# First version of the whole LoRA-conditioned FFN plus RMS-norm FFN kernel: hand-written semaphores on five engines, hi/lo float32r splits, and aliased SBUF and PSUM buffers

A Trainium2 kernel in raw Bass, reviewed for correctness before it was run.

## The reference

~~~python
import numpy as np
import jax
import jax.numpy as jnp
def _softmax(x, axis=-1):
    return jax.nn.softmax(x, axis=axis)
def _gelu(x):
    return jax.nn.gelu(x, approximate=True)
def _silu(x):
    return jax.nn.silu(x)
def _sigmoid(x):
    return jax.nn.sigmoid(x)
def _layernorm(x, axis=-1, eps=1e-05):
    m = jnp.mean(x, axis=axis, keepdims=True)
    v = jnp.var(x, axis=axis, keepdims=True)
    return (x - m) / jnp.sqrt(v + eps)
def _scatter_add(tgt, idx, src, axis=0):
    return tgt.at[idx].add(src)
def _segment_sum(src, seg, n):
    return jax.ops.segment_sum(src, seg, n)
kernel_name = 'mk_adaln_ffn_d1_seqx_r8_bd1800'
def setup_inputs(seed: int=0):
    np.random.seed(seed)
    _w = jnp.asarray
    def _rec_inputs():
        import jax
        import jax.numpy as jnp
        _rk = jax.random.key(seed)
        x = 7.22e-05 + 1 * jax.random.normal(jax.random.fold_in(_rk, 1), (8, 128, 512), jnp.float32)
        _lenS = 128 - jax.random.randint(jax.random.fold_in(_rk, 7), (8,), 0, max(1, 128 // 4) + 1, jnp.int32)
        _lenS2 = 128 - jax.random.randint(jax.random.fold_in(_rk, 8), (8,), 0, max(1, 128 // 4) + 1, jnp.int32)
        itok_B_2_6 = jax.random.randint(jax.random.fold_in(_rk, 11), (8,), 2, 7, jnp.int32)
        return (x, itok_B_2_6)
    x, itok_B_2_6 = _rec_inputs()
    def _L0_cond_setup():
        import jax, jax.numpy as jnp
        import numpy as np
        B, N, H, F = (4, 64, 512, 1376)
        L, R, RANK = (1, 16, 16)
        SCALE = 0.5
        key = jax.random.key(seed)
        ks = jax.random.split(key, 12)
        nrm = lambda k, shape, fan: jax.random.normal(k, shape, jnp.float32) * fan ** (-0.5)
        inp = {'x': jax.random.normal(ks[0], (B, N, H), jnp.float32), 'W_gate': nrm(ks[1], (F, H), H), 'W_up': nrm(ks[2], (F, H), H), 'W_down': nrm(ks[3], (H, F), F), 'A_gate': nrm(ks[4], (L, R, RANK, H), H), 'B_gate': nrm(ks[5], (L, R, F, RANK), RANK), 'A_up': nrm(ks[6], (L, R, RANK, H), H), 'B_up': nrm(ks[7], (L, R, F, RANK), RANK), 'A_down': nrm(ks[8], (L, R, RANK, F), F), 'B_down': nrm(ks[9], (L, R, H, RANK), RANK), 'lora_indices': jax.random.randint(ks[10], (B,), 0, R), 'layer_idx': 0}
        return inp
    _L0_cond_all = _L0_cond_setup()
    _L0_cond_in = {k: v for k, v in _L0_cond_all.items() if k in ('W_gate', 'W_up', 'W_down', 'A_gate', 'B_gate', 'A_up', 'B_up', 'A_down', 'B_down')}
    del _L0_cond_all
    def _L0_ffn_setup():
        import jax, jax.numpy as jnp
        import numpy as np
        RMS_EPS = 1e-05
        key = jax.random.key(seed)
        k1, k2, k3, k4 = jax.random.split(key, 4)
        B, S, H, I = (1, 256, 512, 1792)
        x = jax.random.normal(k1, (B, S, H), dtype=jnp.float32)
        ln_w = jnp.ones((H,), dtype=jnp.float32)
        gate_w = jax.random.normal(k2, (I, H), dtype=jnp.float32) * 0.02
        up_w = jax.random.normal(k3, (I, H), dtype=jnp.float32) * 0.02
        down_w = jax.random.normal(k4, (H, I), dtype=jnp.float32) * 0.02
        return {'x': x, 'ln_w': ln_w, 'gate_w': gate_w, 'up_w': up_w, 'down_w': down_w}
    _L0_ffn_all = _L0_ffn_setup()
    _L0_ffn_in = {k: v for k, v in _L0_ffn_all.items() if k in ('ln_w', 'gate_w', 'up_w', 'down_w')}
    del _L0_ffn_all
    return {'x': x, 'itok_B_2_6': itok_B_2_6, 'L0_cond_W_gate': _L0_cond_in['W_gate'], 'L0_cond_W_up': _L0_cond_in['W_up'], 'L0_cond_W_down': _L0_cond_in['W_down'], 'L0_cond_A_gate': _L0_cond_in['A_gate'], 'L0_cond_B_gate': _L0_cond_in['B_gate'], 'L0_cond_A_up': _L0_cond_in['A_up'], 'L0_cond_B_up': _L0_cond_in['B_up'], 'L0_cond_A_down': _L0_cond_in['A_down'], 'L0_cond_B_down': _L0_cond_in['B_down'], 'L0_ffn_ln_w': _L0_ffn_in['ln_w'], 'L0_ffn_gate_w': _L0_ffn_in['gate_w'], 'L0_ffn_up_w': _L0_ffn_in['up_w'], 'L0_ffn_down_w': _L0_ffn_in['down_w']}
def reference(x, itok_B_2_6, L0_cond_W_gate, L0_cond_W_up, L0_cond_W_down, L0_cond_A_gate, L0_cond_B_gate, L0_cond_A_up, L0_cond_B_up, L0_cond_A_down, L0_cond_B_down, L0_ffn_ln_w, L0_ffn_gate_w, L0_ffn_up_w, L0_ffn_down_w):
    import jax
    import jax.numpy as jnp
    def _L0_cond_ref(x, W_gate, W_up, W_down, A_gate, B_gate, A_up, B_up, A_down, B_down, lora_indices, layer_idx):
        import jax, jax.numpy as jnp
        import numpy as np
        B, N, H, F = (4, 64, 512, 1376)
        L, R, RANK = (1, 16, 16)
        SCALE = 0.5
        def lora_add(base, inp, A, B):
            Ab = A[layer_idx][lora_indices]
            Bb = B[layer_idx][lora_indices]
            t = jnp.einsum('bri,bni->bnr', Ab, inp)
            return base + jnp.einsum('bor,bnr->bno', Bb, t) * SCALE
        gate = lora_add(jnp.einsum('bnh,fh->bnf', x, W_gate), x, A_gate, B_gate)
        up = lora_add(jnp.einsum('bnh,fh->bnf', x, W_up), x, A_up, B_up)
        act = jax.nn.silu(gate) * up
        down = lora_add(jnp.einsum('bnf,hf->bnh', act, W_down), act, A_down, B_down)
        return down
    def _L0_ffn_ref(x, ln_w, gate_w, up_w, down_w):
        import jax, jax.numpy as jnp
        import numpy as np
        RMS_EPS = 1e-05
        var = jnp.mean(jnp.square(x), axis=-1, keepdims=True)
        nx = x * jax.lax.rsqrt(var + RMS_EPS) * ln_w
        g = jnp.einsum('bsh,ih->bsi', nx, gate_w)
        u = jnp.einsum('bsh,ih->bsi', nx, up_w)
        return jnp.einsum('bsi,hi->bsh', jax.nn.silu(g) * u, down_w)
    x = x + _L0_ffn_ref(_L0_cond_ref(x, L0_cond_W_gate, L0_cond_W_up, L0_cond_W_down, L0_cond_A_gate, L0_cond_B_gate, L0_cond_A_up, L0_cond_B_up, L0_cond_A_down, L0_cond_B_down, itok_B_2_6, 0), L0_ffn_ln_w, L0_ffn_gate_w, L0_ffn_up_w, L0_ffn_down_w)
    return x
_drawn_inputs = setup_inputs
def setup_inputs(seed=0):
    import zlib
    import numpy as np
    out = dict(_drawn_inputs(seed))
    spreads = {'L0_ffn_ln_w': (1.0, 0.534)}
    factors = {}
    for name, (base, spread) in spreads.items():
        noise = np.random.default_rng([zlib.crc32(name.encode()), seed]).standard_normal(out[name].shape)
        drawn = base * np.exp(spread * noise) if base else spread * noise
        out[name] = jnp.asarray(drawn.astype(out[name].dtype))
    for name, factor in factors.items():
        out[name] = (out[name] * factor).astype(out[name].dtype)
    return out
~~~

## The kernel

A first version; none has passed the check yet.

The kernel runs the LoRA gate/up/down block, the RMS norm and the second gated FFN on one core for all 1024 tokens, then adds x. Every fp32 operand of the gate, up and down projections is split into a float32r high part (ScalarE) and a remainder (VectorE), and TensorE runs three passes to recover fp32 accuracy. Weights stream through double buffers while the per-user LoRA factors are gathered by index and stacked so that one 96-row matmul adds a pair's correction. Down projections work on 256-token pairs, and a pair's operand buffer `pb` is refilled tile by tile while the previous pair's matmuls finish.

~~~python
from contextlib import ExitStack
import concourse.bass as bass
from concourse import mybir
TOK, H, R, RANK, B = 1024, 512, 16, 16, 8
P = 128
KT = H // P
FC, FF = 11, 14
NT = FC + FF
PAIRS = B // 2
CH = 512
PT = 2 * P
KS = 96
NORM_EPS = 1e-5
LORA_SCALE = 0.5
AD_CUT = 6
def build(nc, xT_in, x_in, idx_in, wgu_in, wd_in, agu_in, bgu_in, ad_in, bd_in, lnw_in, out):
    f32, f32r, i32 = mybir.dt.float32, mybir.dt.float32r, mybir.dt.int32
    ALU, ACT = mybir.AluOpType, mybir.ActivationFunctionType
    ds = bass.ds
    ctx = ExitStack()
    with ctx:
        def sb(name, shape, dt, where=ctx):
            return where.enter_context(nc.sbuf_tensor(name, shape, dt))
        def sem(name):
            return ctx.enter_context(nc.semaphore(name))
        raw_gu = sb("raw_gu", [P, 2, 2, H], f32)
        raw_d = sb("raw_d", [P, 2, H], f32)
        wgu = sb("wgu", [P, 2, 2, 2, H], f32r)
        xT = sb("xT", [P, 2, KT, TOK], f32r)
        wd = sb("wd", [P, FF * 2 * H], f32r)
        pb = sb("pb", [P, FF * 2 * PT], f32r)
        tok = sb("tok", [P, 4, H], f32)
        silu = sb("silu", [P, 2, CH], f32)
        tadd = sb("tadd", [32, 2, PT], f32)
        tsum = sb("tsum", [32, 2, PT], f32)
        mask = sb("mask", [32, 2, PT], f32)
        ident = sb("ident", [P, P], f32)
        lnw = sb("lnw", [P, KT], f32)
        stat = sb("stat", [P, 8], f32)
        idx = sb("idx", [1, B], i32)
        with ExitStack() as early:
            act_c = sb("act_c", [P, FC * TOK], f32, early)
            ad = sb("ad", [P, FC, P], f32r, early)
            ad_raw = sb("ad_raw", [P, B, FC * RANK], f32, early)
        act_f = sb("act_f", [P, FF * TOK], f32)
        wd_t = wd[:, :].rearrange("p (t s h) -> p t s h", t=FF, s=2)
        pb_t = pb[:, :].rearrange("p (t s n) -> p t s n", t=FF, s=2)
        agu = wd[:, 9 * 2 * H:11 * 2 * H].rearrange("p (q k m) -> p q k m", q=PAIRS, k=KT)
        stack = wd[0:KS, 11 * 2 * H:13 * 2 * H].rearrange("p (y q g f) -> p y q g f", y=2, q=PAIRS, g=2)
        bd = wd[0:KS, 11 * 2 * H:13 * 2 * H].rearrange("p (q h) -> p q h", q=PAIRS)
        td = wd[0:KS, 13 * 2 * H:13 * 2 * H + PT]
        bgu = pb[:, 0:4 * FC * P].rearrange("p (s g f) -> p s g f", s=2, g=2)
        tgu01 = wd[0:KS, 13 * 2 * H:14 * 2 * H].rearrange("p (q g n) -> p q g n", q=2, g=2)
        tgu23 = pb[0:KS, 12 * 2 * PT:14 * 2 * PT].rearrange("p (q g n) -> p q g n", q=2, g=2)
        def tgu(q):
            return (tgu01 if q < 2 else tgu23)[:, q % 2]
        ad_hl = ad[:, :, :].rearrange("p t (s b r) -> p t s b r", s=2, b=4)
        agu_raw = act_c[:, 3 * TOK:4 * TOK].rearrange("p (b g k r) -> p b g k r", b=B, g=2, k=KT)
        bgu_raw = act_c[:, 4 * TOK:4 * TOK + 2 * FC * P].rearrange("p (g f) -> p g f", g=2)
        x_raw = act_c[:, 7 * TOK:11 * TOK].rearrange("p (k n) -> p k n", k=KT)
        bd_raw = tok[0:KS, :, :]
        bank = [ctx.enter_context(nc.psum_tensor(f"bank{i}", [P, CH], f32)) for i in range(8)]
        T_BANK = bank[4]
        Y_BANK = [bank[5], bank[2]]
        TR_BANK = [bank[6], bank[7]]
        Z_BANK = [bank[4], bank[5]]
        s_idx = sem("idx_loaded")
        s_lnw = sem("lnw_loaded")
        s_const = sem("consts_made")
        s_memset = sem("memset_done")
        s_x_ld = [[sem(f"x_loaded_{c}{k}") for k in range(KT)] for c in range(2)]
        s_w0_ld = [sem("gate0_loaded"), sem("up0_loaded")]
        s_w_ld = [sem("w_loaded_even"), sem("w_loaded_odd")]
        s_wd_ld = [sem("wd_loaded_even"), sem("wd_loaded_odd")]
        s_agu_ld, s_bgu_ld = sem("agu_loaded"), [sem("bgu_loaded_0"), sem("bgu_loaded_1")]
        s_ad_ld, s_bd_ld = sem("ad_loaded"), sem("bd_loaded")
        s_st_ld = [sem("stack_loaded_even"), sem("stack_loaded_odd")]
        s_hi = {n: sem(f"{n}_hi") for n in ("x", "w", "wd", "agu", "bgu", "ad", "bd", "act", "nx", "t")}
        s_split = {n: sem(f"{n}_split") for n in ("x", "w", "wd", "agu", "bgu", "ad", "bd", "act", "nx")}
        s_gate, s_up = sem("gate_ready"), sem("up_ready")
        s_silu, s_act = sem("silu_done"), sem("act_done")
        s_w_used = sem("w_used")
        s_t, s_tadd, s_tsum, s_tmask, s_tsplit = (sem(n) for n in (
            "t_ready", "tadd_done", "tsum_done", "tmask_done", "t_split"))
        s_pb_used = sem("act_pair_used")
        s_y = sem("y_ready")
        s_ss, s_var, s_std, s_inv = (sem(n) for n in ("squares_done", "var_done", "std_done", "inv_done"))
        s_newton = sem("newton_steps")
        s_y_taken = sem("y_taken")
        s_tr, s_nraw = sem("transposed"), sem("nraw_done")
        s_xr_ld, s_out = [sem("xrow_loaded_0"), sem("xrow_loaded_1")], [sem("out_stored_0"), sem("out_stored_1")]
        block = ctx.enter_context(nc.Block())
        def v32(ap):
            return ap.bitcast(f32)
        def w_loads(i, c):
            return i + (c + 1) // 2
        def wd_loads(i, c):
            return i + c // 2 + 1
        def over_tiles(eng, first, last, body):
            twos = (last - first + 1) // 2
            if twos > 1:
                with eng.Fori(0, twos) as i:
                    body(i, first)
                    body(i, first + 1)
                first += 2 * twos
            for c in range(first, last + 1):
                body(0, c)
        @block.sync
        def _(sp):
            def load_w(i, c):
                n = 2 * i + c
                if not (isinstance(n, int) and n < 2):
                    sp.wait_ge(s_split["w"], 2 * n - 2)
                sp.dma_start(raw_gu[:, c % 2, :, :], wgu_in[ds(n, 1), :, :].rearrange(
                    "o p (g f) -> (o p) g f", g=2)).then_inc(s_w_ld[c % 2], 16)
            def load_wd(i, c):
                n = 2 * i + c
                if not (isinstance(n, int) and n < 1):
                    sp.wait_ge(s_split["wd"], n)
                sp.dma_start(raw_d[:, c % 2, :], wd_in[ds(n, 1), :, :].rearrange(
                    "o p h -> (o p) h")).then_inc(s_wd_ld[c % 2], 16)
            def load_stack(i, c):
                n = 2 * i + c
                for rep, part in enumerate((0, 1, 0)):
                    for q in range(PAIRS):
                        sp.dma_start(v32(stack[32 * rep:32 * rep + 32, c % 2, q]),
                                     v32(bgu[32 * q:32 * q + 32, part, :, ds(n * P, P)])
                                     ).then_inc(s_st_ld[c % 2], 16)
            sp.dma_start(idx[:, :], idx_in[:, :]).then_inc(s_idx, 16)
            sp.dma_start(raw_gu[:, 0, 0, :], wgu_in[0, :, 0:H]).then_inc(s_w0_ld[0], 16)
            for k in range(KT):
                sp.dma_start(x_raw[:, k, 0:CH], xT_in[:, k, 0:CH]).then_inc(s_x_ld[0][k], 16)
            sp.dma_start(raw_gu[:, 0, 1, :], wgu_in[0, :, H:2 * H]).then_inc(s_w0_ld[1], 16)
            sp.dma_start(lnw[:, :], lnw_in[:, :]).then_inc(s_lnw, 16)
            sp.wait_ge(s_idx, 16)
            which = [sp.value_load(idx[0:1, b:b + 1], min_val=0, max_val=R - 1) for b in range(B)]
            for b in range(B):
                sp.dma_start(agu_raw[:, b], agu_in[ds(which[b], 1)].rearrange(
                    "o p (g k r) -> (o p) g k r", g=2, k=KT)).then_inc(s_agu_ld, 16)
            for part, (lo, hi) in enumerate(((0, 2 * P), (2 * P, FC * P))):
                if part == 1:
                    for k in range(KT):
                        sp.dma_start(x_raw[:, k, CH:TOK], xT_in[:, k, CH:TOK]).then_inc(s_x_ld[1][k], 16)
                    load_w(0, 1)
                for b in range(B):
                    sp.dma_start(bgu_raw[RANK * b:RANK * b + RANK, :, lo:hi],
                                 bgu_in[ds(which[b], 1), :, :, lo:hi].rearrange("o r g f -> (o r) g f")
                                 ).then_inc(s_bgu_ld[part], 16)
            sp.wait_ge(s_split["bgu"], 1)
            load_stack(0, 0)
            load_stack(0, 1)
            load_wd(0, 0)
            for b in range(B):
                sp.dma_start(ad_raw[:, b, :], ad_in[ds(which[b], 1)].rearrange("o p f -> (o p) f")
                             ).then_inc(s_ad_ld, 16)
            for rep in range(3):
                for b in range(B):
                    row = 32 * rep + RANK * (b % 2)
                    sp.dma_start(bd_raw[row:row + RANK, b // 2, :],
                                 bd_in[ds(which[b], 1)].rearrange("o r h -> (o r) h")).then_inc(s_bd_ld, 16)
            sp.wait_ge(s_split["bgu"], 2)
            def tile_a(i, c):
                load_w(i, c + 1)
                load_wd(i, c)
                sp.wait_ge(s_w_used, 2 * i + c)
                load_stack(i, c + 1)
            over_tiles(sp, 1, FC - 2, tile_a)
            load_w(0, FC)
            load_wd(0, FC - 1)
            def tile_d(i, c):
                load_w(i, c + 1)
                load_wd(i, c)
            over_tiles(sp, FC, NT - 2, tile_d)
            load_wd(0, NT - 1)
            for t in range(2):
                sp.wait_ge(s_y_taken, 8)
                sp.dma_start(tok[:, 2 + t, :], x_in[t * P:t * P + P, :]).then_inc(s_xr_ld[t], 16)
            def store(q, t):
                sp.wait_ge(s_y_taken, 2 * q + t + 9)
                sp.dma_start(out[ds(q * PT + t * P, P), :], tok[:, 2 + t, :]).then_inc(s_out[t], 16)
            with sp.Fori(0, PAIRS - 1) as q:
                for t in range(2):
                    store(q, t)
                    sp.wait_ge(s_out[t], 16 * q + 16)
                    sp.dma_start(tok[:, 2 + t, :], x_in[ds(q * PT + PT + t * P, P), :]).then_inc(s_xr_ld[t], 16)
            for t in range(2):
                store(PAIRS - 1, t)
            for t in range(2):
                sp.wait_ge(s_out[t], 16 * PAIRS)
        @block.gpsimd
        def _(pool):
            nc.gpsimd.memset(ident[:, :], 0.0).then_inc(s_memset, 1)
            nc.gpsimd.memset(mask[:, :, :], LORA_SCALE).then_inc(s_memset, 1)
            nc.gpsimd.memset(v32(ad[:, :, :]), 0.0).then_inc(s_const, 1)
            pool.wait_ge(s_memset, 2)
            nc.gpsimd.affine_select(out=ident[:, :], in_=ident[:, :], compare_op=ALU.not_equal, fill=1.0,
                                    base=0, pattern=[[-1, P]], channel_multiplier=1).then_inc(s_const, 1)
            nc.gpsimd.affine_select(out=mask[:, :, 0:P], in_=mask[:, :, 0:P], compare_op=ALU.is_ge, fill=0.0,
                                    base=RANK - 1, pattern=[[0, 2], [0, P]], channel_multiplier=-1
                                    ).then_inc(s_const, 1)
            nc.gpsimd.affine_select(out=mask[:, :, P:PT], in_=mask[:, :, P:PT], compare_op=ALU.is_ge, fill=0.0,
                                    base=-RANK, pattern=[[0, 2], [0, P]], channel_multiplier=1
                                    ).then_inc(s_const, 1)
        @block.scalar
        def _(a):
            def hi(name, out, raw):
                nc.scalar.activation(out, raw, ACT.Copy).then_inc(s_hi[name], 1)
            def hi_x(c):
                for k in range(KT):
                    a.wait_ge(s_x_ld[c][k], 16)
                    hi("x", xT[:, 0, k, c * CH:(c + 1) * CH], x_raw[:, k, c * CH:(c + 1) * CH])
            def hi_w(i, c):
                a.wait_ge(s_w_ld[c % 2], 16 * w_loads(i, c))
                if not (isinstance(i, int) and c < 2):
                    a.wait_ge(s_w_used, 2 * i + c - 1)
                for g in range(2):
                    hi("w", wgu[:, c % 2, g, 0, :], raw_gu[:, c % 2, g, :])
            def hi_wd(i, c, base):
                a.wait_ge(s_wd_ld[c % 2], 16 * wd_loads(i, c))
                hi("wd", wd[:, ds((2 * i + c - base) * 2 * H, H)], raw_d[:, c % 2, :])
            def do_silu(i, c, chunk):
                n = 2 * i + c
                a.wait_ge(s_gate, 2 * n + chunk + 1)
                if not (isinstance(n, int) and n < 1):
                    a.wait_ge(s_act, 2 * n - 2 + chunk + 1)
                nc.scalar.activation(silu[:, chunk, :], bank[2 * chunk][:, :], ACT.Silu).then_inc(s_silu, 1)
            def t_parts(m, banks):
                a.wait_ge(s_t, m + 1)
                for j, (src, row) in enumerate(banks):
                    ins = nc.scalar.activation(tadd[:, j, :], src[row:row + 32, 0:PT], ACT.Copy)
                ins.then_inc(s_tadd, 1)
            def act_pair(q, tiles, act, before):
                for ft in tiles:
                    if before is not None:
                        a.wait_ge(s_pb_used, before + ft + 1)
                    hi("act", pb_t[:, ft, 0, :], act[:, ds(q * PT + ft * TOK, PT)])
            def ad_pair(q, lo, n):
                for b in range(2):
                    ins = nc.scalar.activation(
                        ad_hl[:, lo:lo + n, 0, b, :],
                        ad_raw[:, ds(2 * q + b, 1), lo * RANK:(lo + n) * RANK].rearrange(
                            "p o (t r) -> p (o t) r", r=RANK), ACT.Copy)
                ins.then_inc(s_hi["ad"], 1)
            a.wait_ge(s_w0_ld[0], 16)
            hi("w", wgu[:, 0, 0, 0, :], raw_gu[:, 0, 0, :])
            hi_x(0)
            a.wait_ge(s_w0_ld[1], 16)
            hi("w", wgu[:, 0, 1, 0, :], raw_gu[:, 0, 1, :])
            a.wait_ge(s_agu_ld, 16 * B)
            agu_out = agu.rearrange("p q k (s g b r) -> p q k s g b r", s=2, g=2, b=2)
            agu_in4 = agu_raw.rearrange("p (q b) g k r -> p q b g k r", b=2)
            for g in range(2):
                for b in range(2):
                    hi("agu", agu_out[:, :, :, 0, g, b, :], agu_in4[:, :, b, g, :, :])
            a.wait_ge(s_bgu_ld[0], 16 * B)
            hi("bgu", bgu[:, 0, :, 0:2 * P], bgu_raw[:, :, 0:2 * P])
            hi_x(1)
            def t_gate_up(q):
                t_parts(q, [(bank[4 + q], 64), (bank[4 + q], 96)])
                a.wait_ge(s_tmask, q + 1)
                nc.scalar.activation(tgu(q)[0:32], tsum[:, :, :], ACT.Copy).then_inc(s_hi["t"], 1)
            t_gate_up(0)
            t_gate_up(1)
            hi_w(0, 1)
            a.wait_ge(s_bgu_ld[1], 16 * B)
            hi("bgu", bgu[:, 0, :, 2 * P:FC * P], bgu_raw[:, :, 2 * P:FC * P])
            t_gate_up(2)
            t_gate_up(3)
            hi_wd(0, 0, 0)
            do_silu(0, 0, 0)
            do_silu(0, 0, 1)
            def tile(i, c, base):
                hi_w(i, c + 1)
                hi_wd(i, c, base)
                do_silu(i, c, 0)
                do_silu(i, c, 1)
            over_tiles(a, 1, FC - 2, lambda i, c: tile(i, c, 0))
            hi_w(0, FC)
            hi_wd(0, FC - 1, 0)
            do_silu(0, FC - 1, 0)
            for y in range(2):
                a.wait_ge(s_st_ld[y], 16 * 12 * (FC // 2 + 1 - y))
            a.wait_ge(s_ad_ld, 16 * B)
            a.wait_ge(s_const, 4)
            ad_pair(0, 0, AD_CUT)
            ad_pair(0, AD_CUT, FC - AD_CUT)
            a.wait_ge(s_act, 2 * FC - 1)
            act_pair(0, range(FC), act_c, None)
            do_silu(0, FC - 1, 1)
            a.wait_ge(s_bd_ld, 16 * 3 * B)
            a.wait_ge(s_w_used, FC)
            hi("bd", bd, bd_raw)
            def norm(q, t):
                m = 2 * q + t
                a.wait_ge(s_y, m + 1)
                nc.scalar.activation(silu[:, 0, :], Y_BANK[t][:, :], ACT.Square,
                                     accum_out=stat[:, 0:1]).then_inc(s_ss, 1)
                a.wait_ge(s_var, m + 1)
                nc.scalar.activation(stat[:, 2:3], stat[:, 1:2], ACT.Sqrt).then_inc(s_std, 1)
            def hi_nx(q, t):
                m = 2 * q + t
                a.wait_ge(s_nraw, m + 1)
                hi("nx", xT[:, 0, :, ds(m * P, P)], silu[:, 1, :].rearrange("p (k n) -> p k n", k=KT))
            def pair_b(q, last):
                t_parts(PAIRS + q, [(T_BANK, 64)])
                a.wait_ge(s_tmask, PAIRS + q + 1)
                nc.scalar.activation(td[0:32], tsum[:, 0, :], ACT.Copy).then_inc(s_hi["t"], 1)
                if not last:
                    act_pair(q + 1, range(0, AD_CUT), act_c, q * FC)
                    ad_pair(q + 1, 0, AD_CUT)
                norm(q, 0)
                if not last:
                    act_pair(q + 1, range(AD_CUT, FC), act_c, q * FC)
                    ad_pair(q + 1, AD_CUT, FC - AD_CUT)
                hi_nx(q, 0)
                norm(q, 1)
                hi_nx(q, 1)
            with a.Fori(0, PAIRS - 1) as q:
                pair_b(q, False)
            pair_b(PAIRS - 1, True)
            over_tiles(a, FC, NT - 2, lambda i, c: tile(i, c, FC))
            hi_wd(0, NT - 1, FC)
            do_silu(0, NT - 1, 0)
            a.wait_ge(s_act, 2 * NT - 1)
            act_pair(0, range(FF), act_f, None)
            do_silu(0, NT - 1, 1)
            a.wait_ge(s_act, 2 * NT)
            with a.Fori(1, PAIRS) as q:
                act_pair(q, range(FF), act_f, PAIRS * FC + (q - 1) * FF)
        @block.vector
        def _(v):
            def sub(out, raw, part):
                return nc.vector.tensor_tensor(out, raw, v32(part), ALU.subtract)
            def lo(name, count, out, raw, part):
                v.wait_ge(s_hi[name], count)
                sub(out, raw, part).then_inc(s_split[name], 1)
            def lo_x(c):
                for k in range(KT):
                    cols = slice(c * CH, (c + 1) * CH)
                    lo("x", KT * c + k + 1, xT[:, 1, k, cols], x_raw[:, k, cols], xT[:, 0, k, cols])
            def lo_w(i, c, g):
                lo("w", 4 * i + 2 * c + g + 1, wgu[:, c % 2, g, 1, :], raw_gu[:, c % 2, g, :],
                   wgu[:, c % 2, g, 0, :])
            def lo_wd(i, c, base):
                n = 2 * i + c
                at = (n - base) * 2 * H
                lo("wd", n + 1, wd[:, ds(at + H, H)], raw_d[:, c % 2, :], wd[:, ds(at, H)])
            def do_act(i, c, chunk, act, base):
                n = 2 * i + c
                v.wait_ge(s_up, 2 * n + chunk + 1)
                v.wait_ge(s_silu, 2 * n + chunk + 1)
                nc.vector.tensor_tensor(act[:, ds((n - base) * TOK + chunk * CH, CH)], silu[:, chunk, :],
                                        bank[2 * chunk + 1][:, :], ALU.mult).then_inc(s_act, 1)
            def t_whole(m, banks, out):
                k = len(banks)
                v.wait_ge(s_tadd, m + 1)
                for j, (src, row) in enumerate(banks):
                    ins = nc.vector.tensor_tensor(tsum[:, j, :], src[row:row + 32, 0:PT], tadd[:, j, :], ALU.add)
                ins.then_inc(s_tsum, 1)
                v.wait_ge(s_tsum, m + 1)
                nc.vector.tensor_tensor(tsum[:, 0:k, :], tsum[:, 0:k, :], mask[:, 0:k, :], ALU.mult
                                        ).then_inc(s_tmask, 1)
                v.wait_ge(s_hi["t"], m + 1)
                whole = tsum[:, :, :] if k == 2 else tsum[:, 0, :]
                nc.vector.tensor_copy(out[32:64], v32(out[0:32]))
                sub(out[64:96], whole, out[0:32]).then_inc(s_tsplit, 1)
            def act_pair(q, tiles, act, count):
                for ft in tiles:
                    lo("act", count + ft + 1, pb_t[:, ft, 1, :], act[:, ds(q * PT + ft * TOK, PT)],
                       pb_t[:, ft, 0, :])
            def ad_pair(q, lo_t, n, count):
                v.wait_ge(s_hi["ad"], count)
                for b in range(2):
                    ins = sub(ad_hl[:, lo_t:lo_t + n, 1, b, :],
                              ad_raw[:, ds(2 * q + b, 1), lo_t * RANK:(lo_t + n) * RANK].rearrange(
                                  "p o (t r) -> p (o t) r", r=RANK), ad_hl[:, lo_t:lo_t + n, 0, b, :])
                ins.then_inc(s_split["ad"], 1)
            lo_w(0, 0, 0)
            lo_x(0)
            lo_w(0, 0, 1)
            agu_out = agu.rearrange("p q k (s g b r) -> p q k s g b r", s=2, g=2, b=2)
            agu_in4 = agu_raw.rearrange("p (q b) g k r -> p q b g k r", b=2)
            for g in range(2):
                for b in range(2):
                    lo("agu", 2 * g + b + 1, agu_out[:, :, :, 1, g, b, :], agu_in4[:, :, b, g, :, :],
                       agu_out[:, :, :, 0, g, b, :])
            lo("bgu", 1, bgu[:, 1, :, 0:2 * P], bgu_raw[:, :, 0:2 * P], bgu[:, 0, :, 0:2 * P])
            lo_x(1)
            v.wait_ge(s_const, 4)
            def t_gate_up(q):
                t_whole(q, [(bank[4 + q], 0), (bank[4 + q], 32)], tgu(q))
            t_gate_up(0)
            t_gate_up(1)
            lo_w(0, 1, 0)
            lo_w(0, 1, 1)
            lo("bgu", 2, bgu[:, 1, :, 2 * P:FC * P], bgu_raw[:, :, 2 * P:FC * P], bgu[:, 0, :, 2 * P:FC * P])
            t_gate_up(2)
            t_gate_up(3)
            lo_wd(0, 0, 0)
            do_act(0, 0, 0, act_c, 0)
            do_act(0, 0, 1, act_c, 0)
            def tile(i, c, act, base):
                lo_w(i, c + 1, 0)
                lo_w(i, c + 1, 1)
                lo_wd(i, c, base)
                do_act(i, c, 0, act, base)
                do_act(i, c, 1, act, base)
            over_tiles(v, 1, FC - 2, lambda i, c: tile(i, c, act_c, 0))
            lo_w(0, FC, 0)
            lo_w(0, FC, 1)
            lo_wd(0, FC - 1, 0)
            do_act(0, FC - 1, 0, act_c, 0)
            ad_pair(0, 0, AD_CUT, 1)
            ad_pair(0, AD_CUT, FC - AD_CUT, 2)
            act_pair(0, range(FC), act_c, 0)
            do_act(0, FC - 1, 1, act_c, 0)
            lo("bd", 1, bd[32:64], bd_raw[32:64], bd[32:64])
            v.wait_ge(s_lnw, 16)
            def norm(q, t):
                m = 2 * q + t
                v.wait_ge(s_ss, m + 1)
                nc.vector.tensor_scalar(stat[:, 1:2], stat[:, 0:1], 1.0 / H, NORM_EPS, ALU.mult, ALU.add
                                        ).then_inc(s_var, 1)
                v.wait_ge(s_std, m + 1)
                nc.vector.reciprocal(stat[:, 3:4], stat[:, 2:3]).then_inc(s_inv, 1)
                v.wait_ge(s_inv, m + 1)
                steps = [
                    lambda: nc.vector.tensor_scalar(stat[:, 4:5], stat[:, 3:4], stat[:, 3:4], stat[:, 1:2],
                                                    ALU.mult, ALU.mult),
                    lambda: nc.vector.tensor_scalar(stat[:, 5:6], stat[:, 4:5], -0.5, 1.5, ALU.mult, ALU.add),
                    lambda: nc.vector.tensor_tensor(stat[:, 6:7], stat[:, 3:4], stat[:, 5:6], ALU.mult),
                ]
                for k, step in enumerate(steps):
                    step().then_inc(s_newton, 1)
                    v.wait_ge(s_newton, 3 * m + k + 1)
                nc.vector.tensor_scalar(tok[:, t, :], Y_BANK[t][:, :], stat[:, 6:7], None, ALU.mult
                                        ).then_inc(s_y_taken, 1)
            def lo_nx(q, t):
                m = 2 * q + t
                raw = silu[:, 1, :].rearrange("p (k n) -> p k n", k=KT)
                v.wait_ge(s_tr, m + 1)
                nc.vector.tensor_tensor(raw, TR_BANK[t][:, :].rearrange("p (k n) -> p k n", k=KT),
                                        lnw[:, :].unsqueeze(2).to_broadcast([P, KT, P]), ALU.mult
                                        ).then_inc(s_nraw, 1)
                lo("nx", m + 1, xT[:, 1, :, ds(m * P, P)], raw, xT[:, 0, :, ds(m * P, P)])
            def pair_b(q, last):
                t_whole(PAIRS + q, [(T_BANK, 0)], td)
                if not last:
                    act_pair(q + 1, range(0, AD_CUT), act_c, (q + 1) * FC)
                    ad_pair(q + 1, 0, AD_CUT, 2 * q + 3)
                norm(q, 0)
                if not last:
                    act_pair(q + 1, range(AD_CUT, FC), act_c, (q + 1) * FC)
                    ad_pair(q + 1, AD_CUT, FC - AD_CUT, 2 * q + 4)
                lo_nx(q, 0)
                norm(q, 1)
                lo_nx(q, 1)
            with v.Fori(0, PAIRS - 1) as q:
                pair_b(q, False)
            pair_b(PAIRS - 1, True)
            over_tiles(v, FC, NT - 2, lambda i, c: tile(i, c, act_f, FC))
            lo_wd(0, NT - 1, FC)
            do_act(0, NT - 1, 0, act_f, FC)
            act_pair(0, range(FF), act_f, PAIRS * FC)
            do_act(0, NT - 1, 1, act_f, FC)
            def add_x(q, t):
                v.wait_ge(s_xr_ld[t], 16 * q + 16)
                v.wait_ge(s_y, 2 * q + t + 9)
                nc.vector.tensor_tensor(tok[:, 2 + t, :], tok[:, 2 + t, :], Z_BANK[t][:, :], ALU.add
                                        ).then_inc(s_y_taken, 1)
            with v.Fori(0, PAIRS - 1) as q:
                add_x(q, 0)
                act_pair(q + 1, range(FF), act_f, PAIRS * FC + (q + 1) * FF)
                add_x(q, 1)
            add_x(PAIRS - 1, 0)
            add_x(PAIRS - 1, 1)
        @block.tensor
        def _(pe):
            mm = nc.tensor.matmul
            PASSES = ((0, 0), (0, 1), (1, 0))
            def project(par, g, chunk, lora, first=None):
                for k in range(KT):
                    if first is not None:
                        pe.wait_ge(s_split["x"], first + k)
                    for s, r in PASSES:
                        last = k == KT - 1 and s == 1 and not lora
                        ins = mm(bank[2 * chunk + g][:, :], wgu[:, par, g, s, k * P:(k + 1) * P],
                                 xT[:, r, k, chunk * CH:(chunk + 1) * CH],
                                 start=(k == 0 and s == 0 and r == 0), stop=last)
                return ins
            def lora_gu(par, g, chunk):
                for q in (2 * chunk, 2 * chunk + 1):
                    half = (q % 2) * PT
                    ins = mm(bank[2 * chunk + g][:, half:half + PT], stack[:, par, q, g, :], tgu(q)[:, g, :],
                             start=False, stop=True)
                ins.then_inc((s_gate, s_up)[g], 1)
                return ins
            def t_gate_up(q):
                for k in range(KT):
                    for r in range(2):
                        ins = mm(bank[4 + q][:, 0:PT], agu[:, q, k, :], xT[:, r, k, q * PT:(q + 1) * PT],
                                 start=(k == 0 and r == 0), stop=(k == KT - 1 and r == 1))
                ins.then_inc(s_t, 1)
            pe.wait_ge(s_split["w"], 1)
            project(0, 0, 0, True, first=1)
            pe.wait_ge(s_split["w"], 2)
            project(0, 1, 0, True)
            pe.wait_ge(s_split["agu"], 4)
            t_gate_up(0)
            t_gate_up(1)
            project(0, 0, 1, True, first=KT + 1)
            t_gate_up(2)
            t_gate_up(3)
            pe.wait_ge(s_st_ld[0], 16 * 12)
            pe.wait_ge(s_tsplit, 2)
            lora_gu(0, 0, 0)
            lora_gu(0, 1, 0)
            project(0, 1, 1, True)
            pe.wait_ge(s_tsplit, 4)
            lora_gu(0, 0, 1)
            lora_gu(0, 1, 1)
            pe.sem_inc(s_w_used, 1)
            def tile(i, c, lora, between=None):
                n = 2 * i + c
                for chunk in range(2):
                    for g in range(2):
                        if chunk == 0:
                            pe.wait_ge(s_split["w"], 2 * n + g + 1)
                            if lora and g == 0:
                                pe.wait_ge(s_st_ld[c % 2], 16 * 12 * wd_loads(i, c))
                        pe.wait_ge((s_silu, s_act)[g], 2 * n - 2 + chunk + 1)
                        ins = project(c % 2, g, chunk, lora)
                        if lora:
                            ins = lora_gu(c % 2, g, chunk)
                        else:
                            ins.then_inc((s_gate, s_up)[g], 1)
                    if between and chunk == 0:
                        between()
                return ins
            def tile_used(i, c, lora):
                tile(i, c, lora)
                pe.sem_inc(s_w_used, 1)
            over_tiles(pe, 1, FC - 1, lambda i, c: tile_used(i, c, True))
            def down(bank_y, ft, t):
                for s, r in ((0, 0), (0, 1), (1, 0)):
                    ins = mm(bank_y[:, :], pb_t[:, ft, s, t * P:(t + 1) * P], wd_t[:, ft, r, :],
                             start=(ft == 0 and s == 0 and r == 0), stop=False)
                return ins
            def lora_down(q, t):
                mm(Y_BANK[t][:, :], td[:, t * P:(t + 1) * P], bd[:, ds(q, 1), :].rearrange("p o h -> p (o h)"),
                   start=False, stop=True).then_inc(s_y, 1)
            def transposes(q, t):
                pe.wait_ge(s_y_taken, 2 * q + t + 1)
                for k in range(KT):
                    ins = nc.tensor.transpose(TR_BANK[t][:, k * P:(k + 1) * P], tok[:, t, k * P:(k + 1) * P],
                                              ident[:, :])
                ins.then_inc(s_tr, 1)
            def pair_b(q, first):
                if not first:
                    pe.wait_ge(s_y_taken, 2 * q - 1)
                for ft in range(FC):
                    pe.wait_ge(s_split["act"], q * FC + ft + 1)
                    if ft in (0, AD_CUT):
                        pe.wait_ge(s_split["ad"], 2 * q + 1 + (ft > 0))
                    for r in range(2):
                        ins = mm(T_BANK[:, 0:PT], ad[:, ft, :], pb_t[:, ft, r, :],
                                 start=(ft == 0 and r == 0), stop=(ft == FC - 1 and r == 1))
                    if ft == FC - 1:
                        ins.then_inc(s_t, 1)
                    down(Y_BANK[0], ft, 0)
                    if ft == 5 and not first:
                        transposes(q - 1, 1)
                if first:
                    pe.wait_ge(s_silu, 2 * FC)
                for ft in range(FC):
                    down(Y_BANK[1], ft, 1).then_inc(s_pb_used, 1)
                    if ft == 4:
                        if first:
                            pe.wait_ge(s_split["bd"], 1)
                        pe.wait_ge(s_tsplit, PAIRS + q + 1)
                        lora_down(q, 0)
                transposes(q, 0)
                lora_down(q, 1)
            pe.wait_ge(s_split["wd"], FC)
            pe.wait_ge(s_const, 4)
            pair_b(0, True)
            with pe.Fori(1, PAIRS) as q:
                pair_b(q, False)
            def second_half():
                transposes(PAIRS - 1, 1)
                pe.wait_ge(s_split["nx"], 8)
            pe.wait_ge(s_split["nx"], 4)
            tile(0, FC, False, second_half)
            pe.sem_inc(s_w_used, 1)
            over_tiles(pe, FC + 1, NT - 1, lambda i, c: tile_used(i, c, False))
            pe.wait_ge(s_split["wd"], NT)
            with pe.Fori(0, PAIRS) as q:
                for t in range(2):
                    pe.wait_ge(s_y_taken, 2 * q + t + 7)
                    for ft in range(FF):
                        if t == 0:
                            pe.wait_ge(s_split["act"], PAIRS * FC + q * FF + ft + 1)
                        for s, r in PASSES:
                            ins = mm(Z_BANK[t][:, :], pb_t[:, ft, s, t * P:(t + 1) * P], wd_t[:, ft, r, :],
                                     start=(ft == 0 and s == 0 and r == 0), stop=(ft == FF - 1 and s == 1))
                        if ft == FF - 1:
                            ins.then_inc(s_y, 1)
                        elif t == 1:
                            ins.then_inc(s_pb_used, 1)
def kernel(**inputs):
    import numpy as np
    import concourse.bacc as bacc
    from concourse.bass_utils import run_bass_kernel_spmd
    def arr(name):
        return np.asarray(inputs[name])
    def pad_rows(w, rows):
        return np.concatenate([w, np.zeros((rows - w.shape[0],) + w.shape[1:], w.dtype)], 0)
    def gate_up(gate, up, tiles):
        both = np.stack([pad_rows(gate, tiles * P), pad_rows(up, tiles * P)])
        return both.reshape(2, tiles, P, KT, P).transpose(1, 4, 0, 3, 2).reshape(tiles, P, 2 * H)
    def down(w, tiles):
        return pad_rows(w.T, tiles * P).reshape(tiles, P, H)
    x = arr("x").reshape(TOK, H)
    a_gu = np.stack([arr("L0_cond_A_gate")[0], arr("L0_cond_A_up")[0]])
    b_gu = np.stack([arr("L0_cond_B_gate")[0], arr("L0_cond_B_up")[0]])
    b_gu = np.concatenate([b_gu, np.zeros((2, R, FC * P - b_gu.shape[2], RANK), b_gu.dtype)], 2)
    a_d = arr("L0_cond_A_down")[0]
    a_d = np.concatenate([a_d, np.zeros((R, RANK, FC * P - a_d.shape[2]), a_d.dtype)], 2)
    feeds = {
        "xT_in": x.T.reshape(KT, P, TOK).transpose(1, 0, 2),
        "x_in": x,
        "idx_in": arr("itok_B_2_6").reshape(1, B),
        "wgu_in": np.concatenate([gate_up(arr("L0_cond_W_gate"), arr("L0_cond_W_up"), FC),
                                  gate_up(arr("L0_ffn_gate_w"), arr("L0_ffn_up_w"), FF)], 0),
        "wd_in": np.concatenate([down(arr("L0_cond_W_down"), FC), down(arr("L0_ffn_down_w"), FF)], 0),
        "agu_in": a_gu.reshape(2, R, RANK, KT, P).transpose(1, 4, 0, 3, 2).reshape(R, P, 2 * KT * RANK),
        "bgu_in": b_gu.transpose(1, 3, 0, 2),
        "ad_in": a_d.reshape(R, RANK, FC, P).transpose(0, 3, 2, 1).reshape(R, P, FC * RANK),
        "bd_in": arr("L0_cond_B_down")[0].transpose(0, 2, 1),
        "lnw_in": arr("L0_ffn_ln_w").reshape(KT, P).T,
    }
    feeds = {k: np.ascontiguousarray(v) for k, v in feeds.items()}
    nc = bacc.Bacc("TRN2", target_bir_lowering=False, num_devices=1, dynamic_dma_scratch_size=1024)
    args = [nc.dram_tensor(k, v.shape, mybir.dt.from_np(v.dtype), kind="ExternalInput").ap()
            for k, v in feeds.items()]
    out = nc.dram_tensor("out", (TOK, H), mybir.dt.float32, kind="ExternalOutput").ap()
    build(nc, *args, out)
    r = run_bass_kernel_spmd(nc, [feeds], core_ids=[0])
    return r.results[0]["out"].reshape(B, P, H)
~~~

## The check

The check is the build for the chip, then a run in the instruction-level simulator with its race detector on. The run must end, and the outputs must be finite and agree with the reference within bounds. The ways it can end:

A. it passes
B. a data race: two accesses to the same memory (SBUF, PSUM or DRAM) that nothing orders, a PSUM bank conflict among them
C. a semaphore race: a wait that different increments can meet, or an increment or clear that is not ordered with a wait and can change what the wait sees
D. deadlock or hang: instructions wait on each other for ever, whether the build finds the cycle, the simulator stops, or the run times out
E. NaN or inf turns up in an output or on the way
F. wrong values: finite, but they differ from the reference by more than the check allows
G. a read of memory that was never written or still holds another tile's data, or an access out of bounds
H. the build refuses the kernel: no space, an operand or instruction that the hardware rules do not allow, or a check of the builder such as low-precision accumulation
I. the chip stops the program with an error

## The review, before the run

**Space.** The permanent SBUF tensors take about 166.5 KB per partition. With `act_c`, `ad` and `ad_raw` the total is about 222.8 KB, and with `act_f` in their place about 223.8 KB. That fits in 224 KiB with the 1024-byte scratch. PSUM uses eight banks of 2 KiB.

**Aliases in `wd` and `pb`.**
- `agu` is overwritten by `hi_wd` tiles 9 and 10, long after `t_gate_up(3)` was consumed.
- `bgu` lies under `pb_t` tiles 0–10. ScalarE first waits for 6 and 5 stack loads by parity, which matches tiles 0..10.
- `tgu23` starts at element 6144, past the 5632 that the first `act_pair` writes.
- `bd` replaces `stack` after `a.wait_ge(s_w_used, FC)`.
- For ScalarE's reads, `act_f` over `act_c` is ordered by `s_hi["act"]`.

**Weight stream.** `load_w` waits for `2n-2` splits, so the earlier user of that parity is finished. `w_loads` and `wd_loads` give the right counts for the peeled and looped tiles (in `w_loads`, n=12 gives 6, n=13 gives 7). Loads sharing one semaphore are either waited for in full or never in flight together.

**Gate/up banks.** PE waits `2n-2+chunk+1` on `s_silu` or `s_act`, which is exactly the previous tile's reader. The `silu` buffer has the matching `s_act` wait.

**Cond down phase.** `s_t`, `s_tmask` and `s_tsplit` count 4+4. `s_split["ad"]` reaches 2 per pair. `s_y_taken >= 2q-1` frees `Y_BANK[0]`, and `transposes(q-1, 1)` frees `Y_BANK[1]`. `td` is in place before PE's wait at `ft == 4`, so there is no cycle.

**Norm.** Each `stat` column has a same-engine or cross-engine wait. `tok` reuse is covered by `s_tr`, and `TR_BANK` reuse by `s_y_taken`.

**`pe.sem_inc(s_w_used, 1)`.** This is a standalone increment after the tile's last matmul. The Trainium skill's PSUM page says a sequencer-only increment can fire while earlier matmuls are still in flight. The last up-projection's reads of `wgu` and `stack` depend on it. If the race detector models this, it would report a race early. This is a real secondary risk.

**`s_pb_used`, the place that deserves the least trust.** In the cond phase, `down(Y_BANK[1], ft, 1).then_inc(s_pb_used, 1)` runs 11 times for each of 4 pairs, giving 44. ScalarE's waits there agree.

In the last phase ScalarE calls `act_pair(q, range(FF), act_f, PAIRS * FC + (q - 1) * FF)`. It therefore waits for `44 + 14(q-1) + ft + 1`, expecting 14 increments per pair. PE does this:

`if ft == FF - 1: ins.then_inc(s_y, 1)`
`elif t == 1: ins.then_inc(s_pb_used, 1)`

The last tile increments only `s_y`, so a pair gives 13. After q=0 the semaphore stands at 57.

For q=1, ScalarE refills tiles 0..12 on values 45..57. At `ft = 13` it waits for 58. VectorE's `lo("act", ...)` for that tile waits for `s_hi["act"]` at 44+14+14 = 72, which stays at 71.

PE in q=1, t=0 consumes tiles 0..12, then waits at `ft = 13` for `s_split["act"]` at 72. The next `s_pb_used` increments are in q=1, t=1, behind that wait.

ScalarE waits for PE, PE for VectorE, and VectorE for ScalarE. SP is left in `store(0, 1)` waiting for `s_y_taken` at 10, because `add_x(0, 1)` follows the blocked `act_pair`. No other code increments `s_pb_used`, so nothing breaks the cycle.

**Numerics and layout.** The `PASSES` order, the 96-row hi/hi/lo against hi/lo/hi stacking, the mask (rows 0–15 for the first user, 16–31 for the second) and the zero padding of 1376 to 1408 are all consistent. Only the output rows after the first 128 are never reached.

**Build.** Remaining doubts are bitcast f32 writes into float32r tensors and register-valued waits and slices. Neither is visibly illegal.

Chances: A 2%, B 16%, C 3%, D 66%, E 1%, F 2%, G 2%, H 7%, I 1%.

Forecast: D.

## The result

The version failed with a data race.

~~~text
RaceCondition: Single-core race (core 0)
WRITE(tsum) without proper synchronization with prior op READ(tsum) which is DVE instruction #20, but this WRITE is only synchronized with DVE instructions through #18.
Prior Instruction I-1385 : DVE TensorTensor out=[dt.float32r@wd_set+930816:[[14336, 32], [1, 512]]] in=[dt.float32@tsum_set:[[512, 32], [1, 512]], dt.float32@wd_set+13312:[[14336, 32], [1, 512]]] op=AluOpType.subtract  update:S[t_split]++1
Current Instruction I-1387 : DVE TensorTensor wait:S[tadd_done]>=2 out=[dt.float32@tsum_set:[[512, 32], [1, 256]]] in=[dt.float32@bank5_set:[[512, 32], [1, 256]], dt.float32@tadd_set:[[512, 32], [1, 256]]] op=AluOpType.add 
~~~

## The repair

A later version passed the same check. Against the failing version:

~~~diff
--- before.py
+++ after.py
@@ -79,7 +79,6 @@
         s_split = {n: sem(f"{n}_split") for n in ("x", "w", "wd", "agu", "bgu", "ad", "bd", "act", "nx")}
         s_gate, s_up = sem("gate_ready"), sem("up_ready")
         s_silu, s_act = sem("silu_done"), sem("act_done")
-        s_w_used = sem("w_used")
         s_t, s_tadd, s_tsum, s_tmask, s_tsplit = (sem(n) for n in (
             "t_ready", "tadd_done", "tsum_done", "tmask_done", "t_split"))
         s_pb_used = sem("act_pair_used")
@@ -162,7 +161,7 @@
             def tile_a(i, c):
                 load_w(i, c + 1)
                 load_wd(i, c)
-                sp.wait_ge(s_w_used, 2 * i + c)
+                sp.wait_ge(s_up, 4 * i + 2 * c)
                 load_stack(i, c + 1)
             over_tiles(sp, 1, FC - 2, tile_a)
             load_w(0, FC)
@@ -212,7 +211,7 @@
             def hi_w(i, c):
                 a.wait_ge(s_w_ld[c % 2], 16 * w_loads(i, c))
                 if not (isinstance(i, int) and c < 2):
-                    a.wait_ge(s_w_used, 2 * i + c - 1)
+                    a.wait_ge(s_up, 4 * i + 2 * c - 2)
                 for g in range(2):
                     hi("w", wgu[:, c % 2, g, 0, :], raw_gu[:, c % 2, g, :])
             def hi_wd(i, c, base):
@@ -231,7 +230,9 @@
                 ins.then_inc(s_tadd, 1)
             def act_pair(q, tiles, act, before):
                 for ft in tiles:
-                    if before is not None:
+                    if before is not None and ft == FF - 1:
+                        a.wait_ge(s_y, 2 * q + 8)
+                    elif before is not None:
                         a.wait_ge(s_pb_used, before + ft + 1)
                     hi("act", pb_t[:, ft, 0, :], act[:, ds(q * PT + ft * TOK, PT)])
             def ad_pair(q, lo, n):
@@ -288,7 +289,7 @@
             act_pair(0, range(FC), act_c, None)
             do_silu(0, FC - 1, 1)
             a.wait_ge(s_bd_ld, 16 * 3 * B)
-            a.wait_ge(s_w_used, FC)
+            a.wait_ge(s_up, 2 * FC)
             hi("bd", bd, bd_raw)
             def norm(q, t):
                 m = 2 * q + t
@@ -326,7 +327,7 @@
             do_silu(0, NT - 1, 1)
             a.wait_ge(s_act, 2 * NT)
             with a.Fori(1, PAIRS) as q:
-                act_pair(q, range(FF), act_f, PAIRS * FC + (q - 1) * FF)
+                act_pair(q, range(FF), act_f, PAIRS * FC + (q - 1) * (FF - 1))
         @block.vector
         def _(v):
             def sub(out, raw, part):
@@ -354,6 +355,8 @@
             def t_whole(m, banks, out):
                 k = len(banks)
                 v.wait_ge(s_tadd, m + 1)
+                if not (isinstance(m, int) and m < 1):
+                    v.wait_ge(s_tsplit, m)
                 for j, (src, row) in enumerate(banks):
                     ins = nc.vector.tensor_tensor(tsum[:, j, :], src[row:row + 32, 0:PT], tadd[:, j, :], ALU.add)
                 ins.then_inc(s_tsum, 1)
@@ -492,7 +495,7 @@
                 for q in (2 * chunk, 2 * chunk + 1):
                     half = (q % 2) * PT
                     ins = mm(bank[2 * chunk + g][:, half:half + PT], stack[:, par, q, g, :], tgu(q)[:, g, :],
-                             start=False, stop=True)
+                             start=False, stop=(q % 2 == 1))
                 ins.then_inc((s_gate, s_up)[g], 1)
                 return ins
             def t_gate_up(q):
@@ -519,7 +522,6 @@
             pe.wait_ge(s_tsplit, 4)
             lora_gu(0, 0, 1)
             lora_gu(0, 1, 1)
-            pe.sem_inc(s_w_used, 1)
             def tile(i, c, lora, between=None):
                 n = 2 * i + c
                 for chunk in range(2):
@@ -537,10 +539,7 @@
                     if between and chunk == 0:
                         between()
                 return ins
-            def tile_used(i, c, lora):
-                tile(i, c, lora)
-                pe.sem_inc(s_w_used, 1)
-            over_tiles(pe, 1, FC - 1, lambda i, c: tile_used(i, c, True))
+            over_tiles(pe, 1, FC - 1, lambda i, c: tile(i, c, True))
             def down(bank_y, ft, t):
                 for s, r in ((0, 0), (0, 1), (1, 0)):
                     ins = mm(bank_y[:, :], pb_t[:, ft, s, t * P:(t + 1) * P], wd_t[:, ft, r, :],
@@ -591,8 +590,7 @@
                 pe.wait_ge(s_split["nx"], 8)
             pe.wait_ge(s_split["nx"], 4)
             tile(0, FC, False, second_half)
-            pe.sem_inc(s_w_used, 1)
-            over_tiles(pe, FC + 1, NT - 1, lambda i, c: tile_used(i, c, False))
+            over_tiles(pe, FC + 1, NT - 1, lambda i, c: tile(i, c, False))
             pe.wait_ge(s_split["wd"], NT)
             with pe.Fori(0, PAIRS) as q:
                 for t in range(2):
~~~

## Which parts matter

Each of these was run through the same check:

- only the part of the repair at lines 165 to 215 (from `sp.wait_ge(s_w_used, 2 * i + c)`) of the failing version: failed with a data race, as before
- only the part of the repair at lines 234 to 291 (from `if before is not None:`) of the failing version: failed with a data race, as before
- only the part of the repair at lines 495 to 522 (from `start=False, stop=True)`) of the failing version: failed with a data race, as before
- only the part of the repair at lines 540 to 595 (from `def tile_used(i, c, lora):`) of the failing version: failed with a data race, as before
- the repair without its part at lines 82 to 82 (from `s_w_used = sem("w_used")`) of the failing version: passed the check
- the repair without its part at lines 329 to 357 (from `act_pair(q, range(FF), act_f, PAIRS * FC + (q - 1) * FF)`) of the failing version: failed with a data race, as before

## Why

The fault is the reuse of `tsum` inside `t_whole` on VectorE. One call ends with a read of it:

`sub(out[64:96], whole, out[0:32]).then_inc(s_tsplit, 1)`

The next call begins with a write of it, after one wait only:

`v.wait_ge(s_tadd, m + 1)`
`ins = nc.vector.tensor_tensor(tsum[:, j, :], src[row:row + 32, 0:PT], tadd[:, j, :], ALU.add)`

Only PE waits on `s_tsplit`; VectorE never does.

The message can be placed exactly. VectorE's instructions, counted from 1, run as follows:
- `lo_w` 1
- `lo_x(0)` 2 to 5
- `lo_w` 6
- agu 7 to 10
- bgu 11
- `lo_x(1)` 12 to 15

Then `t_gate_up(0)` has its two adds at 16 and 17, the mask multiply at 18, the `tensor_copy` at 19 and the `sub` at 20. The prior instruction writes `wd_set+930816`, which is 64·14336 + 13312: partition 64 at column 13·1024, so `tgu(0)[64:96]`. The current instruction reads `bank5` and waits for `tadd_done>=2`, so it is the first add of `t_gate_up(1)`.

Why the order stops at #18: the multiply increments `s_tmask`, and ScalarE waits for it before its `tgu(0)` copy. ScalarE later runs `t_parts(1)` and increments `s_tadd` to 2. That chain carries #18 and nothing after it. The `sub`'s only increment goes to `s_tsplit`, which is not on the chain. For this pair the checker gave no credit for VectorE's program order.

By the code the same gap stands before `t_gate_up(2)` and `t_gate_up(3)`, since PE first waits on `s_tsplit` after issuing `t_gate_up(3)`. From `pair_b` on, PE has waited on the previous `s_tsplit` before it raises `s_t`, so those calls are ordered.

The repair's cure is `v.wait_ge(s_tsplit, m)`, skipped for m = 0. Each call increments `s_tsplit` once, by its last reader of `tsum`, so a count of m means every earlier read has finished. It is a true ordering of the two accesses and does not merely hide them from the checker. The runs agree: the repair without lines 329 to 357 fails as before, and four other parts applied alone fail as before. Lines 329 to 357 hold a second change, the `(FF - 1)` count. It acts only in the last phase, far after this race. No run separates the two lines.

Lines with nothing to do with this race:
- **Line 82.** Restoring the unused `s_w_used` semaphore still passes.
- **`s_w_used` replaced by `s_up`.** An increment standing apart from the matmuls gives way to one attached to the last up matmul of each chunk, two to a tile. The Trainium skill's PSUM page says a sequencer-only increment is no completion signal. Whether this checker would have objected is not run.
- **`stop=(q % 2 == 1)`.** Its need is not run.
- **`s_pb_used` and `s_y`.** These mend a second fault that the run never reached. The last phase raises `s_pb_used` 13 times per pair. In code order, ScalarE at q=1, `ft = 13` waits for 58 while the count is 57. VectorE's `lo` for that tile waits for `s_hi["act"]` at 72. PE at q=1, t=0, `ft = 13` waits for `s_split["act"]` at 72, and its next `s_pb_used` increments stand after that wait, in t=1. The three wait for each other. That deadlock is worked out from the code, not run.

## On a chip

Probably only the checker objects to the reported pair. By the model of held instructions on the Trainium skill's page "VectorE: DVE Perf Modes", the add into `tsum` at partition 0 is held until earlier Vector instructions finish, because the previous output began at partition 64, in another quadrant. The page calls this a model that no vendor document describes, its measured same-engine hazards are reads after writes, and no chip run is shown.

## The review in hindsight

The review forecast D and gave B 16%, and its stated race suspect was `s_w_used`, not `tsum`. The line "`s_t`, `s_tmask` and `s_tsplit` count 4+4." is right as far as it goes: the counts and waits agree. The review did not ask which wait frees `tsum` for the next `t_whole`, and `tsum` is never mentioned as a buffer.

The code shows the gap before any run. A list of the waits in `t_whole` holds `s_tadd`, `s_tsum` and `s_hi["t"]`. In the four `t_gate_up` calls `s_tadd`, the only one of them before the first write of `tsum`, does not carry the previous call's closing `sub`, whose only increment is to `s_tsplit`. The same function offers a contrast: between the add and the multiply on `tsum` it does place a same-engine wait, `v.wait_ge(s_tsum, m + 1)`.

The deadlock arithmetic, 57 against 58, holds against the code, and the repair changes ScalarE's waits there. But that wait lies in the last phase, while `t_gate_up(1)` runs near the start, so the run met the race first. The question was the first failure, and an earlier candidate on a scratch buffer had not been closed.

## What to carry to other kernels

In hand-synchronised code, list for each scratch buffer its last reader in one use and its first writer in the next, and name the wait that joins them, even when both are on one engine. Matching semaphore totals do not show this: `s_tsplit` counted correctly and the reuse of `tsum` before `t_gate_up(1)`, `t_gate_up(2)` and `t_gate_up(3)` was still unguarded. A chain through another engine orders nothing later than the instruction whose increment it carries. When a late deadlock is found, go on looking for earlier faults, because the check reports the first one.
